# A change to a kernel

A Trainium2 kernel in Tile. Each change is traced through the code before it is run; then its result is given, and at the end why.

## The inputs

From the reference program:

~~~python
kernel_name = 'mk_recurrent_d2_jaxref_r8_9585d6'
~~~

The reference program's inputs, by name, type and shape:

~~~text
L0_attn_x: float32 [4, 512, 128]
L0_attn_Wq: float32 [128, 1024]
L0_attn_Wk: float32 [128, 1024]
L0_attn_Wv: float32 [128, 1024]
L0_attn_Wo: float32 [1024, 128]
L0_attn_betas: float32 [1, 16, 1, 64]
L0_attn_memory0: float32 [1, 16, 64, 64]
L0_attn_z0: float32 [1, 16, 1, 64]
L0_ffn_Wr: float32 [128, 8]
L0_ffn_Wg: float32 [8, 128, 64]
L0_ffn_Wu: float32 [8, 128, 64]
L0_ffn_Wd: float32 [8, 64, 128]
L0_ffn_Sg: float32 [128, 128]
L0_ffn_Su: float32 [128, 128]
L0_ffn_Sd: float32 [128, 128]
L0_ffn_expert_bias: float32 [8]
L1_attn_Wq: float32 [128, 128]
L1_attn_bq: float32 [128]
L1_attn_Wk: float32 [128, 128]
L1_attn_bk: float32 [128]
L1_attn_Wv: float32 [128, 128]
L1_attn_bv: float32 [128]
L1_attn_Wo: float32 [128, 128]
L1_attn_bo: float32 [128]
L1_attn_phase_modulators: float32 [16, 16]
L1_attn_interference_weights: float32 [16]
L1_ffn_wg1: float32 [128, 32]
L1_ffn_bg1: float32 [32]
L1_ffn_wg2: float32 [32, 8]
L1_ffn_w_in: float32 [8, 128, 256]
L1_ffn_w_out: float32 [8, 256, 128]
~~~

## The kernel

This version passes the check below. Parts that the changes do not touch are left out, as marked.

~~~python
import math
from contextlib import ExitStack
from types import SimpleNamespace
import numpy as np
import concourse.bass as bass
import concourse.tile as tile
from concourse import bass_isa, mybir
from concourse.masks import make_identity
from concourse._compat import with_exitstack
F32 = mybir.dt.float32
I32 = mybir.dt.int32
BF16 = mybir.dt.bfloat16
# ... lines 13 to 15 left out
AX = mybir.AxisListType
PSUM = bass.MemoryType.PSUM
P = 128
B, S, D = 4, 512, 128
# ... lines 20 to 23 left out
SUM_MIN, SUM_MAX = 1e-25, 1e30
# ... lines 25 to 27 left out
H1, D1, WL = 16, 8, 16
WC = 8
KERR = 2.7e-18 * 1000000.0
SCALE1 = 1.0 / math.sqrt(D1)
COS_IS_ONE = 2.0**-13
A = 0.325
LIMIT = 0.65
# ... lines 35 to 41 left out
def channel_weights():
    s = LIMIT * np.cos((np.arange(161) + 0.5) * np.pi / 161)
    a = (1 - np.cos((np.arange(81) + 0.5) * np.pi / 81)) / 2
    parts = [np.exp(f * A * s) for f in (1, 2, 3)] + [s * s, s, np.ones_like(s)]
    c = np.linalg.lstsq(np.stack(parts, 1), np.exp(np.outer(s, a)), rcond=1e-15)[0]
    return np.polynomial.chebyshev.chebfit(2 * a - 1, c.T, POLY).T
def bc(ap, axis, n):
    shape = list(ap.shape)
    return ap.unsqueeze(axis).to_broadcast(shape[:axis] + [n] + shape[axis:])
class Kernel:
    def __init__(self, ctx, tc, ins, out):
        self.ctx, self.tc, self.nc, self.i, self.out = ctx, tc, tc.nc, ins, out
    def tiles_of(self, x, n):
        b, g, p = n // 4, (n // 2) % 2, n % 2
        return x[b].rearrange("(g q p t) d -> g p q t d", g=2, q=32, p=2, t=4)[g, p]
# ... lines 57 to 98 left out
    def load_memory(self, pool):
# ... lines 100 to 107 left out
        for p in range(2):
            half = slice(p * 64, p * 64 + 64)
# ... lines 110 to 114 left out
        for a in range(2):
            half = self.cap[a * 64 : a * 64 + 64, a, :]
# ... lines 117 to 121 left out
    def load_memory_any(self, pool):
# ... lines 123 to 126 left out
        for p in range(2):
            half = slice(p * 64, p * 64 + 64)
# ... lines 129 to 133 left out
        for p in range(2):
            half = self.mask[p * 64 : p * 64 + 64, :]
# ... lines 136 to 159 left out
    def load_second(self, pool):
        nc, i = self.nc, self.i
        self.w1, self.b1, self.wt, self.bt = {}, {}, {}, {}
        for w in ("q", "k", "v"):
# ... lines 164 to 174 left out
            if w != "v":
                self.b1[w] = pool.tile([P, 1], F32, name=f"l1b{w}")
                nc.gpsimd.dma_start(out=self.b1[w], in_=i[f"L1_attn_b{w}"].unsqueeze(1))
        self.b1["o"] = pool.tile([P, D], F32, name="l1bo")
# ... lines 179 to 190 left out
        self.wo_rep = pool.tile([P, 4, D], F32, name="wo_rep")
        nc.gpsimd.memset(self.wo_rep, 0.0)
        wo = i["L1_attn_Wo"].rearrange("(q u d) f -> q d u f", u=4, q=4)
        for q in range(4):
            for o in range(2):
                rows = slice(o * 64 + q * WL, o * 64 + (q + 1) * WL)
# ... lines 197 to 237 left out
    def mm1(self, *args, **kw):
        return self.pin(self.nc.tensor.matmul(*args, **kw))
    def act1(self, *args, **kw):
        return self.pin(self.nc.scalar.activation(*args, **kw))
    def vec1(self, ins):
        return self.pin(ins)
# ... lines 244 to 247 left out
        for at in range(0, 96, 32):
# ... lines 249 to 263 left out
    def norm_ffn0(self, layer):
# ... lines 265 to 267 left out
        with tc.tile_pool(name=f"f0_{layer}", bufs=1) as pool, tc.tile_pool(
            name=f"f0p_{layer}", bufs=1, space=PSUM
        ) as psum:
# ... lines 271 to 280 left out
            def sums(b):
                self.norm_sums(pool, mv, layer, range(b * 4, b * 4 + 4))
# ... lines 283 to 327 left out
                at = pool.tile([P, 4, 2, NE], F32, name=name("at", b), tag="at", bufs=2)
# ... lines 329 to 332 left out
            def weights(b):
# ... lines 334 to 336 left out
                left, parts = at[:, :, 0], self.parts0[b % 2]
# ... lines 338 to 391 left out
            late = None
            for b in range(B):
                for j in range(NE // 2):
# ... lines 395 to 413 left out
                    late = b, j, h, self.wd[:, j, :]
# ... lines 415 to 417 left out
    def attn0(self, xnT, g0, stack, psum, between):
        nc, tc = self.nc, self.tc
        halves = [slice(0, 64), slice(64, 128)]
        self.sums0 = self.late.tile([P, 2, 2, 4], F32, name="sums0")
        nc.vector.memset(self.sums0, 1.0)
        pool = stack.enter_context(tc.tile_pool(name="a0", bufs=2))
        drams = stack.enter_context(
            tc.tile_pool(name="a0d", bufs=2, space=bass.MemoryType.DRAM)
# ... lines 426 to 439 left out
        def project(h):
            if h >= 2 * B:
                return []
            qkv[h] = dst = [
                pool.tile([P, 32, 64], F32, name=f"pj{h}_{wi}", tag=f"pj{wi}")
                for wi in range(2)
            ]
            vd[h] = drams.tile([2, P * 16, DK], F32, name=f"vd{h}", tag="vd")
            def chunk_v(p, k):
                ps = narrow(f"pv{h}_{p}_{k}")
                self.mm1(
                    ps, lhsT=xnT[h // 2][:, h % 2 * 2 + p, :],
                    rhs=self.wqkv[2][:, k * S : (k + 1) * S], start=True, stop=True,
                )
                t = pool.tile([P, S], F32, name=f"vt{h}_{p}_{k}", tag="vt")
                self.act1(t, ps, AF.Copy)
                nc.sync.dma_start(
                    out=vd[h][p].rearrange("(q k c) d -> k q (c d)", k=2, c=8)[k], in_=t
                )
            def chunk(wi, cq):
                ps = narrow(f"pp{h}_{wi}_{cq}").rearrange("p (c k) -> p c k", c=4)
                for c4 in range(4):
                    c = cq * 4 + c4
                    for p in range(2):
                        self.mm1(
                            ps[halves[p], c4, :],
                            lhsT=self.wqkv[wi][:, c * 64 : c * 64 + 64],
                            rhs=xnT[h // 2][:, h % 2 * 2 + p, :], start=True, stop=True,
                        )
                view = dst[wi].rearrange("d k (t c) -> d (k t) c", c=16)
                self.act1(
                    view[:, :, cq * 4 : cq * 4 + 4], ps.rearrange("d c k -> d k c"), AF.Copy
                )
            qk = [(lambda wi=wi, cq=cq: chunk(wi, cq)) for wi in (1, 0) for cq in range(4)]
            v = [(lambda p=p, k=k: chunk_v(p, k)) for p in range(2) for k in range(2)]
            return v + qk if h else qk[:4] + v + qk[4:]
# ... lines 476 to 555 left out
        def update(n):
            old = self.mz[(n % 8 + 1) % 2 + 1 if n % 8 else 0]
            new = self.mz[n % 2 + 1]
# ... lines 559 to 566 left out
            for p in range(2):
                half = halves[p]
# ... lines 569 to 573 left out
            for p in range(2):
                half = halves[p]
# ... lines 576 to 580 left out
        def attend(n):
# ... lines 582 to 590 left out
            sums = pool.tile([P, 2, 4], F32, name=f"rd{n}", tag="rd")
# ... lines 592 to 614 left out
        def output(h):
            ps = wide(f"po{h}")
            for c in range(16):
                for p in range(2):
                    self.mm1(
                        ps[:, p, 0:D], lhsT=attT[h][halves[p], c].rearrange("v s x -> v (s x)"),
                        rhs=self.wo[halves[p], c, :],
                        start=(c == 0), stop=(c == 15),
                    )
            two = slice(h * 2, h * 2 + 2)
            gate = g0[h // 2][:, h % 2 * 2 : h % 2 * 2 + 2, :]
            sg = pool.tile([P, 2, D], F32, name=f"sg{h}", tag="sg")
            self.vec1(nc.vector.tensor_tensor(sg, ps[:, :, 0:D], gate, ALU.mult))
            nc.gpsimd.tensor_add(self.x[:, two, :], self.x[:, two, :], sg)
# ... lines 629 to 645 left out
        for n in range(nseg):
# ... lines 647 to 650 left out
            more = nxt and not last(n + 1)
# ... lines 652 to 687 left out
    def begin_ffn1(self, pool, psum, layer):
# ... lines 689 to 701 left out
        def sums(b):
            self.norm_sums(pool, mv, layer, range(b * 4, b * 4 + 4))
# ... lines 704 to 739 left out
            at = pool.tile([P, 4, 2, NE], F32, name=name("at", b), tag="at", bufs=2)
# ... lines 741 to 775 left out
    def ffn1(self, first, between):
        late = None
        for b in range(B):
            for e in range(NE):
# ... lines 780 to 784 left out
                late = b, e
        first.down(*late)
    def gate1(self, pool, acc, name):
        t = pool.tile([P, 4, D], F32, name=f"th{name}", tag="pr1", bufs=2)
# ... lines 789 to 806 left out
    def chebyshev(self, pool, a2, name):
        nc = self.nc
        rows, n = a2.shape
# ... lines 810 to 818 left out
    def heads1(self, pool, keep):
        nc = self.nc
        of = {}
# ... lines 822 to 840 left out
        for at in range(0, P, 32):
            rows = slice(at, at + 32)
            nc.vector.tensor_scalar_mul(
                self.count[rows, 3], of[D1][rows], SCALE1**2 * (1.0 if at == 96 else 2.0)
            )
        return of
    def mixing1(self, pool, keep, of):
        nc = self.nc
        w = channel_weights()
        self.to_den = keep.tile([P, 2, 4, 4, WL], F32, name="to_den")
        self.to_mix = keep.tile([P, 2, 2, 4, 32], F32, name="to_mix")
        nc.gpsimd.memset(self.to_mix, 0.0)
# ... lines 853 to 862 left out
        a2 = pool.tile([P, H1 * WL], F32, name="a2")
        nc.vector.tensor_scalar_mul(a2, self.scl.rearrange("p h w -> p (h w)"), 2.0 / SCALE1)
        t = self.chebyshev(pool, a2, "hw")
        for x in range(2):
            own = pool.tile([P, POLY + 1], F32, name=f"own{x}")
            for j in range(3):
                sel = pool.tile([P, 1], F32, name=f"sel{x}_{j}")
# ... lines 870 to 876 left out
            acc = pool.tile([P, H1 * WL], F32, name=f"acc_{x}")
# ... lines 878 to 882 left out
            nc.vector.tensor_tensor(
                self.to_den[:, x], acc.rearrange("p (q u w) -> p u q w", u=4, q=4),
                bc(bc(of[32], 1, 4), 3, WL), ALU.mult,
# ... lines 886 to 895 left out
        for k in range(POLY + 1):
            nc.vector.tensor_tensor(
                part if k else c, bc(cw[:, :, k], 2, 2), bc(t[:, k], 1, 6), ALU.mult
# ... lines 899 to 902 left out
        for x in range(2):
            for j in range(3):
                ch = pool.tile([P, 2, 4], F32, name=f"ch{x}_{j}")
                nc.vector.tensor_tensor(
                    ch, bc(c[:, 3 * x + j], 2, 4), bc(of[WL], 1, 2), ALU.mult
                )
                nc.vector.tensor_copy(
                    self.to_mix[:, x, :, :, 9 * j : 9 * j + D1], bc(ch, 3, D1)
                )
    def begin1(self):
        nc, keep = self.nc, self.keep1
        self.bounds = keep.tile([P, 2 * B * H1 + 2], F32, name="bounds")
        self.feat = keep.tile([P, 16, ROWS1 + P], F32, name="feat")
        nc.gpsimd.memset(self.feat[:, :, ROWS1 - 1 : ROWS1], 1.0)
        self.sets1 = []
        for k in range(2):
            strip = keep.tile([P, 4, H1, STRIP], F32, name=f"strip{k}")
            nc.gpsimd.memset(strip, 0.0)
            nc.gpsimd.memset(strip[:, :, :, 26:27], 1.0)
            lin = keep.tile([P, 2, 4, 4, 32], F32, name=f"lin{k}")
            nc.gpsimd.memset(lin, 0.0)
            self.sets1.append((strip, lin))
        self.rows1 = keep.tile([P, 4, S], F32, name="rows1")
        nc.gpsimd.memset(self.rows1[64:65], 1.0)
        self.rows2 = keep.tile([P, 4, S], F32, name="rows2")
        self.now1, self.banks1, self.inv1, self.prod1 = {}, {}, {}, {}
    def prepare1(self, b, xnT, psum, tag):
        nc, pool, toks = self.nc, self.a1q, xnT[b]
        strip, lin = self.sets1[b % 2]
        norms = self.bounds[:, 0 : 2 * B * H1].rearrange("p (a b h) -> p a b h", a=2, b=B)
        now = self.now1[b] = {"strip": strip, "lin": lin}
        def tokens(w):
            def pe():
                ps = psum.tile([P, 4, D], F32, name=f"pt{w}{b}", tag=tag[0], bufs=tag[1])
                for k in range(4):
                    self.mm1(
                        ps[:, k, :], lhsT=toks[:, k, :], rhs=self.wt[w],
                        start=True, stop=True,
                    )
                return ps
            def rest(ps):
                if w == "v":
                    self.vec1(nc.vector.tensor_tensor(
                        strip[:, :, :, 18:26], ps.rearrange("p k (h d) -> p k h d", d=D1),
                        bc(self.bt[w].rearrange("p (h d) -> p h d", d=D1), 1, 4), ALU.add,
                    ))
                    return
                twice = pool.tile([P, 4 * H1, 2 * D1], F32, name=f"tok{w}{b}", tag="tok")
                t = twice[:, :, 0:D1]
                self.vec1(nc.vector.tensor_tensor(
                    t.rearrange("p (k h) d -> p k h d", k=4),
                    ps.rearrange("p k (h d) -> p k h d", d=D1),
                    bc(self.bt[w].rearrange("p (h d) -> p h d", d=D1), 1, 4), ALU.add,
                ))
                sq = pool.tile([P, 4 * H1, D1], F32, name=f"tsq{w}{b}", tag="tsq")
                nc.gpsimd.tensor_mul(sq, t, t)
                now["squares" + w] = sq
                if w == "q":
                    return
                fours = "p (g r) d -> p g r d"
                nc.gpsimd.tensor_copy(
                    self.feat[:, :, 0:32].rearrange("p g (r d) -> p g r d", r=4),
                    t.rearrange(fours, r=4),
                )
                nc.gpsimd.tensor_copy(
                    self.feat[:, :, 32:64], sq.rearrange("p (g r) d -> p g (r d)", r=4)
                )
                nc.gpsimd.tensor_copy(twice[:, :, D1 : 2 * D1], t)
                for d in range(1, 5):
                    at = ROWS1 + 32 * (d - 1)
                    nc.gpsimd.tensor_mul(
                        self.feat[:, :, at : at + 32].rearrange("p g (r d) -> p g r d", r=4),
                        t.rearrange("p (g r) d -> p g r d", r=4),
                        twice[:, :, d : d + D1].rearrange("p (g r) d -> p g r d", r=4),
                    )
            return pe, rest
        def sizes(w):
            def rest(_):
                size = pool.tile([P, 4, H1], F32, name=f"size{w}{b}", tag="size")
                self.vec1(nc.vector.tensor_reduce(
                    size.rearrange("p k h -> p (k h)"), now["squares" + w], AX.X, ALU.add
                ))
                self.vec1(nc.vector.tensor_reduce(
                    norms[:, int(w == "k"), b], size.rearrange("p k h -> p h k"), AX.X, ALU.max
                ))
            return (lambda: None), rest
        def project(w):
            def pe():
# ... lines 991 to 999 stand in the diff
                    )
                    for k in range(2):
                        nc.sync.dma_start(out=dram[:, k * D1 : (k + 1) * D1, :], in_=t)
                dram = now["parts" + w] = self.a1d.tile(
                    [H1, 2, 4, D1, S], BF16, name=f"{w}d{b}", tag=f"{w}d"
                )
                for k in range(3):
                    part = pool.tile([P, S], BF16, name=f"part{w}{b}_{k}", tag=f"part{k}")
                    nc.gpsimd.tensor_copy(part, t)
                    if k < 2:
                        left = pool.tile([P, S], F32, name=f"left{w}{b}_{k}", tag="left", bufs=2)
                        nc.gpsimd.tensor_sub(left, t, part)
                        t = left
                    for x in range(2):
# ... lines 1014 to 1020 stand in the diff
                for x, (at, rows) in enumerate(((0, ROWS1), (ROWS1, P))):
                    for k in range(4):
                        self.mm1(
                            ps[:rows, x], lhsT=self.feat[:, k * 4 + m, at : at + rows],
                            rhs=strip[:, k, 4 * m : 4 * m + 4, 18:27],
                            start=(k == 0), stop=(k == 3),
                        )
                return ps
            def rest(ps):
                for slot in range(3):
                    self.vec1(nc.vector.tensor_tensor(
                        lin[:ROWS1, 0, m, :, 9 * slot : 9 * slot + 9], ps[:ROWS1, 0],
                        bc(self.count[:ROWS1, slot], 2, 9), ALU.mult,
                    ))
                self.vec1(nc.vector.tensor_tensor(
                    lin[:, 1, m, :, 0:9], ps[:, 1], bc(self.count[:, 3], 2, 9), ALU.mult
# ... lines 1037 to 1044 stand in the diff
        nc, now = self.nc, self.now1[b]
        for w in ("q", "k"):
            src = now["parts" + w].rearrange("(r m) x i d s -> m x r (i d) s", m=4)[m]
            for x in range(2):
                t = self.a1q.tile([P, S], BF16, name=f"{w}{x}_{b}_{m}", tag=f"{w}{x}", bufs=3)
                nc.sync.dma_start(out=t, in_=src[x])
                now[w, x, m] = t
    def features1(self, b, m):
        nc = self.nc
        src = self.now1[b]["dram"].rearrange("(r m) j s -> m r j s", m=4)[m]
        one, two = self.rows1[:, m], self.rows2[:, m]
# ... lines 1056 to 1058 left out
        other = self.a1q.tile([P, S], F32, name=f"other{b}_{m}", tag="other", bufs=1)
        for d in range(1, 5):
            rows = slice(d * 32 - 32, d * 32)
            nc.sync.dma_start(out=two[rows], in_=src[:, d : d + D1])
            nc.sync.dma_start(out=other[rows], in_=src[:, 0:D1])
        nc.gpsimd.tensor_mul(two, two, other)
    def bank1(self, b, m):
        now, psum = self.now1[b], self.a1p
        def pe():
            ps = psum.tile([P, S], F32, name=f"b1_{b}_{m}", tag="mix", bufs=2)
            for x, (rows, t) in enumerate(((ROWS1, self.rows1), (P, self.rows2))):
                self.mm1(
                    ps, lhsT=now["lin"][:rows, x, m].rearrange("p r d -> p (r d)"),
# ... lines 1072 to 1082 stand in the diff
            ps = psum.tile([P, S], F32, name=f"den{b}_{mm}", tag="mix", bufs=2)
            for x in range(2):
                for o in range(2):
                    m = 2 * mm + o
                    self.mm1(
                        ps[o * 64 : o * 64 + 64],
                        lhsT=self.to_den[:, x, m].rearrange("p q w -> p (q w)"),
                        rhs=self.banks1[b, m, x], start=(x == 0), stop=(x == 1),
# ... lines 1091 to 1099 stand in the diff
        def pe():
            out = []
            for o in range(2):
                ps = psum.tile([P, S], F32, name=f"mix{b}_{mm}_{x}_{o}", tag="mix", bufs=2)
                rows = slice(o * 64, o * 64 + 64)
                self.mm1(
                    ps, lhsT=self.to_mix[rows, x, mm].rearrange("p q r -> p (q r)"),
                    rhs=self.inv1[b, mm][rows], start=True, stop=True,
                )
                out.append(ps)
            return out
        def rest(out):
            for o in range(2):
                m = 2 * mm + o
                t = self.a1.tile([P, S], F32, name=f"pr{b}_{m}_{x}", tag=f"pr{x}", bufs=4 - 2 * x)
                self.vec1(self.nc.vector.tensor_mul(t, self.banks1[b, m, x], out[o]))
                if x == 0:
                    self.prod1[b, m] = t
                else:
                    self.nc.gpsimd.tensor_add(self.prod1[b, m], self.prod1[b, m], t)
        return pe, rest
    def output1(self, b, g1):
        nc, psum = self.nc, self.a1p
        def pe():
            po = psum.tile([P, 4, D], F32, name=f"po1_{b}", tag="mix", bufs=2)
            for k in range(4):
                for m in range(4):
                    self.mm1(
                        po[:, k, :], lhsT=self.prod1[b, m][:, k * P : (k + 1) * P],
                        rhs=self.wo_rep[:, m], start=(m == 0), stop=(m == 3),
                    )
            return po
        def rest(po):
            y = self.a1.tile([P, 4, D], F32, name=f"y{b}", tag="pr1", bufs=2)
            self.vec1(nc.vector.tensor_tensor(y, po, bc(self.b1["o"], 1, 4), ALU.add))
            nc.gpsimd.tensor_mul(y, y, g1[b])
            nc.gpsimd.tensor_add(y, y, self.x[:, b * 4 : b * 4 + 4, :])
# ... lines 1137 to 1142 stand in the diff
        with tc.tile_pool(name="a1", bufs=2) as self.a1, tc.tile_pool(
            name="a1p", bufs=1, space=PSUM
        ) as self.a1p:
            pool, psum = self.a1, self.a1p
            def scores(i):
                b, m, k = i // 16, i // 4 % 4, i % 4
                now = self.now1[b]
                out = [
                    psum.tile([P, 2, S], F32, name=f"s{i}_{pair}", tag="s", bufs=2)
                    for pair in range(2)
                ]
                for x in range(2):
                    for r in range(4):
                        rows = slice(r * 32, r * 32 + 32)
                        self.mm1(
                            out[r // 2][:, r % 2],
                            lhsT=now["k", x, m][rows, k * P : (k + 1) * P],
                            rhs=now["q", x, m][rows], start=(x == 0), stop=(x == 1),
                        )
                return out
            def function(i, f, src):
                out = []
                for pair in range(2):
                    t = pool.tile([P, 2, S], F32, name=f"e{f}_{i}_{pair}", tag=f"e{f}", bufs=4)
                    if f == 0:
                        self.act1(t, src[pair], AF.Exp, scale=SCALE1 * A)
# ... lines 1169 to 1174 left out
            def over_keys(i, f, ex):
                b, m, k = i // 16, i // 4 % 4, i % 4
                if k == 0 and f == 0:
                    self.acc = psum.tile([P, S], F32, name=f"acc{b}_{m}", tag="acc")
                at = 18 - 9 * f
                for r in range(4):
                    self.mm1(
                        self.acc[r * 32 : r * 32 + 32],
                        lhsT=self.now1[b]["strip"][:, k, m * 4 + r, at : at + 32],
                        rhs=ex[r // 2][:, r % 2],
                        start=(k == 0 and f == 0), stop=(k == 3 and f == 2),
                    )
            def bank0(i):
                t = pool.tile([P, S], F32, name=f"bank0_{i}", tag="bank0", bufs=3)
# ... lines 1189 to 1211 stand in the diff
                    self.gate1(pool, g1[b], b)
                if t % 4 == 2:
                    m = t // 4 + 2
                    if b + m // 4 < B:
                        self.operands1(b + m // 4, m % 4)
                if t == 0:
# ... lines 1218 to 1270 stand in the diff
        with tc.tile_pool(name="a0c", bufs=2) as pool, tc.tile_pool(
            name="a0cp", bufs=2, space=PSUM
        ) as psum:
            nc.scalar.activation(self.gate, self.gate, AF.Sigmoid)
            vone = []
            for k in range(3):
                t = pool.tile([P, 4, 2, DK + 1], F32, name=f"vone{k}", bufs=1)
                nc.gpsimd.memset(t[:, :, :, DK : DK + 1], 1.0)
                vone.append(t)
            n_seg = 0
            for b in range(B):
                mz = self.mz0
                for g in range(2):
                    qT, kT, vT, sqT = self.project0_any(pool, psum, xnT, b, g)
                    attT = pool.tile([P, 4, 4, P], F32, name=f"attT{b}_{g}", tag="attT")
                    for s in range(4):
                        mz = self.segment0_any(
                            pool, psum, f"{b}_{g}_{s}", s, qT, kT, vT, sqT, attT, mz,
# ... lines 1289 to 1291 left out
                    cols = attT.rearrange("v s h (r c) -> v (s h r) c", c=16)
                    for p in range(2):
                        n, half = b * 4 + g * 2 + p, slice(p * 64, p * 64 + 64)
                        po = psum.tile([P, D], F32, name=f"po{n}", tag="proj")
                        for c in range(16):
                            nc.tensor.matmul(
                                po, lhsT=cols[half, :, c], rhs=self.wo[half, c, :],
                                start=(c == 0), stop=(c == 15),
                            )
                        sg = pool.tile([P, D], F32, name=f"sg{n}", tag="sg")
                        nc.vector.tensor_mul(sg, po, g0[b][:, g * 2 + p, :])
                        nc.vector.tensor_add(self.x[:, n, :], self.x[:, n, :], sg)
    def project0_any(self, pool, psum, xnT, b, g):
        nc = self.nc
        outs = []
        for wi, w in enumerate(self.wqkv):
            dst = pool.tile([P, 32, 64], F32, name=f"pj{b}_{g}_{wi}", tag=f"pj{wi}")
            view = dst.rearrange("d k (t c) -> d (k t) c", c=16)
            for cq in range(4):
                ps = psum.tile([P, 4, P], F32, name=f"pp{b}_{g}_{wi}_{cq}", tag="proj")
# ... lines 1312 to 1326 left out
        sq = pool.tile([P, 32, 64], F32, name=f"sq{b}_{g}", tag="sq")
# ... lines 1328 to 1331 left out
    def segment0_any(self, pool, psum, name, s, qT, kT, vT, sqT, attT, mz, vone, last):
        nc = self.nc
        halves = [slice(0, 64), slice(64, 128)]
# ... lines 1335 to 1342 left out
        nc.vector.scalar_tensor_tensor(
            pr, sc, 1.0 / math.sqrt(DK), bc(self.mask, 1, 8), ALU.mult, ALU.add
        )
        nmx = pool.tile([P, 8], F32, name=f"nmx{name}", tag="nmx")
        nc.vector.tensor_reduce(nmx, pr, AX.X, ALU.max, negate=True)
        nc.vector.tensor_add(pr, pr, bc(nmx, 2, 64))
        nc.scalar.activation(pr, pr, AF.Exp)
        den = pool.tile([P, 8], F32, name=f"den{name}", tag="den")
        nc.vector.tensor_reduce(den, pr, AX.X, ALU.add)
        nc.vector.reciprocal(den, den)
        nc.vector.tensor_mul(pr, pr, bc(den, 2, 64))
# ... lines 1354 to 1374 left out
        for p in range(2):
            mm = psum.tile([P, 4, DK + 1], F32, name=f"mm{name}_{p}", tag=f"m{p}", bufs=1)
            for hp in range(4):
                for a in range(2):
                    nc.tensor.matmul(
                        mm[halves[a], hp, :], lhsT=sqT[halves[p], s * 8 + 2 * hp + a, :],
                        rhs=mz[halves[p], hp, a, :], start=True, stop=True,
                    )
            rm = pool.tile([P, 4], F32, name=f"rm{name}_{p}", tag="rm")
            nc.vector.reciprocal(rm, mm[:, :, DK])
            nc.vector.tensor_mul(t2[:, :, p, :], mm[:, :, 0:DK], bc(rm, 2, DK))
        if not last:
            new = pool.tile([P, 4, 2, DK + 1], F32, name=f"mz{name}", tag="mz")
            for a in range(2):
                mu = psum.tile([P, 4, DK + 1], F32, name=f"mu{name}_{a}", tag=f"m{a}", bufs=1)
# ... lines 1390 to 1395 left out
                nc.vector.tensor_add(new[:, :, a, :], mz[:, :, a, :], mu)
        else:
            new = None
# ... lines 1399 to 1426 left out
    def project1_any(self, xnT, keep):
        nc, tc = self.nc, self.tc
        self.qk = {}
        with tc.tile_pool(name="p1", bufs=1) as pool, tc.tile_pool(
            name="p1p", bufs=1, space=PSUM
        ) as psum:
            for w in ("q", "k"):
                t = keep.tile([P, 4, NT, P], F32, name=f"l1{w}T")
                for u in range(4):
                    for b in range(B):
                        ps = psum.tile([P, 4, P], F32, name=f"pq{w}_{u}_{b}", tag="pq", bufs=4)
# ... lines 1438 to 1441 left out
                        nc.scalar.activation(
                            t[:, u, b * 4 : b * 4 + 4, :], ps, AF.Identity,
                            bias=self.b1[w][:, u : u + 1],
                        )
                self.qk[w] = t
            self.v = keep.tile([P, NT, D], F32, name="l1v")
            for b in range(B):
                ps = psum.tile([P, 4, D], F32, name=f"pv1_{b}", tag="pv", bufs=2)
# ... lines 1450 to 1454 left out
                nc.vector.tensor_tensor(
                    self.v[:, b * 4 : b * 4 + 4, :], ps, bc(self.bv, 1, 4), ALU.add
                )
    def attn1_any(self, g1):
        nc, tc = self.nc, self.tc
        tag = "c"
        with tc.tile_pool(name=f"a1{tag}", bufs=2) as pool, tc.tile_pool(
            name=f"a1p{tag}", bufs=2, space=PSUM
        ) as psum:
            for b in range(B):
                for qt in range(4):
                    n = b * 4 + qt
                    comb = pool.tile([P, D], F32, name=f"comb{tag}{n}", tag="comb")
                    for h in range(H1):
                        self.head1(pool, psum, f"{tag}{n}_{h}", n, b, h, comb)
# ... lines 1470 to 1473 left out
                    po = psum.tile([P, D], F32, name=f"po1{tag}{n}", tag="o")
                    nc.tensor.matmul(po, lhsT=cT, rhs=self.w1["o"], start=True, stop=True)
                    y = pool.tile([P, D], F32, name=f"y{tag}{n}", tag="y")
                    nc.vector.tensor_tensor(y, po, self.b1["o"], ALU.add)
                    nc.gpsimd.tensor_mul(y, y, g1[b][:, qt, :])
                    nc.gpsimd.tensor_add(y, y, self.x[:, n, :])
                    nc.sync.dma_start(out=self.tiles_of(self.out, n), in_=y)
    def head1(self, pool, psum, name, n, b, h, comb):
        nc = self.nc
        u, rows = h // 4, slice((h % 4) * 32, (h % 4) * 32 + D1)
        ps = psum.tile([P, S], F32, name=f"s{name}", tag="s")
        nc.tensor.matmul(
            ps, lhsT=self.qk["q"][rows, u, n, :],
            rhs=self.qk["k"][rows, u, b * 4 : b * 4 + 4, :], start=True, stop=True,
        )
        acc = pool.tile([P, S], F32, name=f"acc{name}", tag="acc")
        for w0 in range(0, WL, WC):
            part = f"{name}_{w0}"
            ex = pool.tile([P, WC, S], F32, name=f"ex{part}", tag="ex", bufs=3)
            den = pool.tile([P, WC], F32, name=f"den{part}", tag="den")
            scl = self.scl[:, h, w0 : w0 + WC]
            nc.vector.tensor_tensor(ex, bc(ps, 1, WC), bc(scl, 2, S), ALU.mult)
            tu = pool.tile([P, WC, S], F32, name=f"tu{part}", tag="tu", bufs=1)
            tm = pool.tile([P, WC, S], F32, name=f"tm{part}", tag="tm", bufs=1)
# ... lines 1498 to 1503 left out
            nc.vector.tensor_reduce(nmx, ex, AX.X, ALU.max, negate=True)
            for w in range(WC):
                nc.scalar.activation(
                    ex[:, w, :], ex[:, w, :], AF.Exp, bias=nmx[:, w : w + 1],
                    accum_out=den[:, w : w + 1],
                )
            nc.vector.reciprocal(den, den)
            nc.vector.tensor_mul(den, den, self.iw[:, w0 : w0 + WC])
            for w in range(WC):
                if w0 + w == 0:
                    nc.vector.tensor_scalar_mul(acc, ex[:, w, :], den[:, w : w + 1])
                else:
                    nc.vector.scalar_tensor_tensor(
                        acc, ex[:, w, :], den[:, w : w + 1], acc, ALU.mult, ALU.add
# ... lines 1518 to 1531 left out
    def run(self):
# ... lines 1533 to 1545 left out
        self.x = self.top.tile([P, NT, D], F32, name="x")
        late = self.late = ctx.enter_context(tc.tile_pool(name="late", bufs=1))
        with tc.tile_pool(name="wf1", bufs=1) as wf1, tc.tile_pool(name="f1", bufs=1) as f1:
            stack = ExitStack()
            w0 = stack.enter_context(tc.tile_pool(name="w0", bufs=1))
            with tc.tile_pool(name="wf0", bufs=1) as wf0:
# ... lines 1552 to 1554 left out
            self.load_second(late)
            self.load_experts(wf1)
            with tc.tile_pool(name="ap", bufs=1, space=PSUM) as psum:
                first = self.begin_ffn1(f1, psum, 1)
                left = self.attn0(xnT, g0, stack, psum, {
                    18: [(first.sums, 0)], 19: [(first.sums, 1)],
# ... lines 1561 to 1566 left out
                second, prep = ExitStack(), []
                def begin():
                    stack.close()
                    keep, a1q, dram, mx = (
                        tc.tile_pool(name="a1k", bufs=1, side="right"),
                        tc.tile_pool(name="a1q", bufs=1, side="right"),
                        tc.tile_pool(name="a1d", bufs=2, space=bass.MemoryType.DRAM),
                        tc.tile_pool(name="mx", bufs=1, side="right"),
                    )
                    self.keep1, self.a1q, self.a1d = map(second.enter_context, (keep, a1q, dram))
                    self.begin1()
                    self.mx1 = mixing.enter_context(mx)
# ... lines 1579 to 1586 stand in the diff
                    (0, 4): [(first.sums, 3)], (0, 5): [(first.scale, 2, 4), (first.normed, 2)],
                    (0, 6): [(first.turned, 2), (first.normed, 3)],
                    (0, 7): [(first.turned, 3), (first.hidden, 2)],
                    (1, 0): [(first.hidden, 3)], (1, 1): [(first.logits, 2), (first.logits, 3)],
                    (1, 2): [(first.chosen, 2)], (1, 4): [(first.chosen, 3)],
                }
                for k in range(11):
                    between[1 + (5 + k) // NE, (5 + k) % NE] = [(prepare,)]
                self.ffn1(first, between)
                self.scales1(self.mx1, late)
                self.mixing1(self.mx1, late, self.of1)
                mixing.close()
        flag = self.attn1(first.xnT, first.acc)
        second.close()
        over = nc.values_load(flag[0:1, 0:1], min_val=0, max_val=1)
        with tc.If(over > 0):
            self.run_any()
    def run_any(self):
        tc = self.tc
        with tc.tile_pool(name="wf1c", bufs=1) as wf1:
            self.load_experts(wf1)
            with tc.tile_pool(name="w0c", bufs=1) as w0:
# ... lines 1609 to 1612 left out
            with tc.tile_pool(name="f1c", bufs=1) as pool, tc.tile_pool(
                name="f1cp", bufs=1, space=PSUM
            ) as psum:
                first = self.begin_ffn1(pool, psum, 3)
                for b in range(B):
                    first.sums(b)
                first.scale(0, B)
                for b in range(B):
# ... lines 1621 to 1623 left out
                for b in range(B):
                    self.gate1(pool, first.acc[b], f"c{b}")
        with tc.tile_pool(name="keep", bufs=1) as keep:
            with tc.tile_pool(name="l2c", bufs=1) as pool:
                self.load_second_any(pool, keep)
                self.project1_any(first.xnT, keep)
# ... lines 1630 to 1634 left out
def kernel(**inputs):
# ... lines 1636 to 1640 left out
    for name in inputs:
        a = _np.ascontiguousarray(inputs[name])
        arrays[f"in_{name}_dram"] = a
        args[name] = nc.dram_tensor(
# ... lines 1645 to 1654 left out
~~~

## The check

Each version is built for the chip and then run in the instruction-level simulator with its race detector on. The run must end, and the outputs must be finite and agree with the reference within bounds. A version can fail by a data race, a semaphore race, a deadlock, NaN or inf, wrong values, a read of memory that it has not written, or a refusal by the build. The simulator fills memory that was never written with NaN and refuses most reads of bytes that still belong to an earlier tile. Tile gives a tile its slot at its first write; tiles of one tag take their slots in the order in which the code first writes them, while other ready work may be reordered; a deadlock over slots is found when the kernel is built. The race detector takes semaphore waits and drains, with what follows from them, as order. Queue order serves between TensorE's matmuls and transposes, except in the row-tile case below; on another engine it does not order a compute instruction's write after an earlier compute instruction's read, whatever the distance. It also counts as data races, when nothing orders them, two engines on one PSUM bank and 32-partition quadrant, reads included; two matmuls from different row tiles of one tiling mode into one bank and quadrant; and two Pool instructions in which different Q7 cores both read or both write the same 16 partitions, the cores being counted from each operand's start partition. A wait on an engine's compute instruction covers its earlier compute instructions. Most reads of SBUF or PSUM bytes last written under another tensor's name are refused, padding included.

## Change 1, to the kernel above

~~~diff
--- before.py
+++ after.py
@@ -991,9 +991,11 @@
                 ps = psum.tile([P, S], F32, name=f"pj{w}{b}", tag=tag[0], bufs=tag[1])
                 self.mm1(ps, lhsT=self.w1[w], rhs=toks, start=True, stop=True)
                 return ps
-            def rest(ps):
+            def evict(ps):
                 t = pool.tile([P, S], F32, name=f"{w}T{b}", tag="qT")
                 self.act1(t, ps, AF.Identity, bias=self.b1[w])
+                return t
+            def rest(t):
                 if w == "q":
                     dram = now["dram"] = self.a1d.tile(
                         [H1, 2 * D1, S], F32, name=f"qd{b}", tag="qd"
@@ -1014,7 +1016,7 @@
                         for i, pair in enumerate(MEET[x]):
                             if pair[w == "k"] == k:
                                 nc.sync.dma_start(out=dram[:, x, i], in_=part)
-            return pe, rest
+            return pe, rest, evict
         def forms(m):
             def pe():
                 ps = psum.tile([P, 2, 4, 9], F32, name=f"pl{b}_{m}", tag=tag[0], bufs=tag[1])
@@ -1037,8 +1039,8 @@
                 ))
             return pe, rest
         return {
-            0: tokens("k"), 2: tokens("v"), 3: project("k"), 4: project("q"), 5: forms(0),
-            6: forms(1), 7: sizes("k"), 11: forms(2), 12: forms(3), 13: tokens("q"),
+            0: tokens("k"), 1: tokens("v"), 2: project("k"), 3: project("q"), 5: forms(0),
+            7: forms(1), 8: sizes("k"), 10: forms(2), 11: forms(3), 13: tokens("q"),
             15: sizes("q"),
         }
     def operands1(self, b, m):
@@ -1072,11 +1074,11 @@
                     rhs=t[:rows, m], start=(x == 0), stop=(x == 1),
                 )
             return ps
-        def rest(ps):
+        def evict(ps):
             t = self.a1.tile([P, S], F32, name=f"bank1_{b}_{m}", tag="bank1", bufs=3)
             self.act1(t, ps, AF.Copy)
             self.banks1[b, m, 1] = t
-        return pe, rest
+        return pe, (lambda _: None), evict
     def sums1(self, b, mm):
         psum = self.a1p
         def pe():
@@ -1091,9 +1093,11 @@
                     )
             return ps
         def rest(ps):
-            t = self.a1.tile([P, S], F32, name=f"inv{b}_{mm}", tag="inv", bufs=1)
-            self.vec1(self.nc.vector.reciprocal(t, ps))
-            self.inv1[b, mm] = t
+            t = self.inv1[b, mm] = self.a1.tile([P, S], F32, name=f"inv{b}_{mm}", tag="inv", bufs=1)
+            def inverse(half):
+                self.vec1(self.nc.vector.reciprocal(t[:, half], ps[:, half]))
+            inverse(slice(0, S // 2))
+            return lambda: inverse(slice(S // 2, S))
         return pe, rest
     def quotients1(self, b, mm, x):
         psum = self.a1p
@@ -1137,6 +1141,84 @@
             for k in range(4):
                 nc.sync.dma_start(out=self.tiles_of(self.out, b * 4 + k), in_=y[:, k])
         return pe, rest
+    def large1(self, flag):
+        nc, keep, bounds, nb = self.nc, self.a1, self.bounds, 2 * B * H1
+        nc.vector.tensor_reduce(bounds[:, nb : nb + 1], self.sums0[:, 0], AX.XY, ALU.max)
+        nc.vector.tensor_reduce(
+            bounds[:, nb + 1 : nb + 2], self.sums0[:, 1], AX.XY, ALU.min, negate=True
+        )
+        every = keep.tile([P, nb + 2], F32, name="every")
+        nc.gpsimd.partition_all_reduce(every, bounds, P, bass_isa.ReduceOp.max)
+        big = keep.tile([P, B * H1], F32, name="big")
+        nc.vector.tensor_mul(big, every[:, 0 : B * H1], every[:, B * H1 : nb])
+        most = keep.tile([P, 1], F32, name="most")
+        nc.vector.tensor_reduce(most, big, AX.X, ALU.max)
+        bad = keep.tile([P, 3], F32, name="bad")
+        nc.vector.tensor_scalar(bad[:, 0:1], most, (LIMIT / SCALE1) ** 2, None, ALU.is_gt)
+        nc.vector.tensor_scalar(bad[:, 1:2], every[:, nb : nb + 1], SUM_MAX, None, ALU.is_gt)
+        nc.vector.tensor_scalar(
+            bad[:, 2:3], every[:, nb + 1 : nb + 2], -SUM_MIN, None, ALU.is_gt
+        )
+        nc.vector.tensor_reduce(most, bad, AX.X, ALU.max)
+        nc.vector.tensor_copy(flag, most)
+    def end1(self, b, g1):
+        nc, pool, psum = self.nc, self.a1, self.a1p
+        v = nc.vector
+        y = pool.tile([P, 4, D], F32, name="ye", tag="pr1", bufs=2)
+        x = self.x[:, b * 4 : b * 4 + 4, :]
+        nc.gpsimd.tensor_mul(y, g1[b], bc(self.b1["o"], 1, 4))
+        nc.gpsimd.tensor_add(y, y, x)
+        den = psum.tile([P, 4, P], F32, name="dene", tag="prep")
+        inv = pool.tile([P, 4, P], F32, name="inve", tag="inv", bufs=1)
+        out = [psum.tile([P, 2, S], F32, name=f"oute{k}", tag="s", bufs=2) for k in range(2)]
+        mixed, prods = {}, {}
+        def cols(k):
+            return slice(k * P, (k + 1) * P)
+        def sums(k):
+            for x in range(2):
+                for o in range(2):
+                    self.mm1(
+                        den[o * 64 : o * 64 + 64, k],
+                        lhsT=self.to_den[:, x, 2 + o].rearrange("p q w -> p (q w)"),
+                        rhs=self.banks1[b, 2 + o, x][:, cols(k)], start=(x == 0), stop=(x == 1),
+                    )
+            self.vec1(v.reciprocal(inv[:, k], den[:, k]))
+        def mix(k):
+            ps = [
+                psum.tile([P, 2, P], F32, name=f"mixe{k}_{o}", tag="mix", bufs=2)
+                for o in range(2)
+            ]
+            t = prods[k] = pool.tile([P, 2, 2, P], F32, name=f"pre{k}", tag="pr0", bufs=4)
+            for x in range(2):
+                for o in range(2):
+                    rows = slice(o * 64, o * 64 + 64)
+                    self.mm1(
+                        ps[o][:, x], lhsT=self.to_mix[rows, x, 1].rearrange("p q r -> p (q r)"),
+                        rhs=inv[rows, k], start=True, stop=True,
+                    )
+            for x in range(2):
+                for o in range(2):
+                    self.vec1(v.tensor_mul(
+                        t[:, x, o], self.banks1[b, 2 + o, x][:, cols(k)], ps[o][:, x]
+                    ))
+        def output(k):
+            po, t = out[k // 2][:, k % 2, 0:D], prods[k]
+            parts = [(self.prod1[b, m][:, cols(k)], m) for m in range(2)]
+            parts += [(t[:, x, o], 2 + o) for x in range(2) for o in range(2)]
+            for j, (lhsT, m) in enumerate(parts):
+                self.mm1(
+                    po, lhsT=lhsT, rhs=self.wo_rep[:, m], start=(j == 0),
+                    stop=(j == len(parts) - 1),
+                )
+            r = pool.tile([P, D], F32, name=f"re{k}", tag="re", bufs=2)
+            self.vec1(v.tensor_mul(r, po, g1[b][:, k]))
+            self.vec1(v.tensor_add(r, r, y[:, k]))
+            nc.sync.dma_start(out=self.tiles_of(self.out, b * 4 + k), in_=r)
+        for f, k in (
+            (sums, 0), (sums, 1), (mix, 0), (sums, 2), (mix, 1), (output, 0), (sums, 3), (mix, 2),
+            (output, 1), (mix, 3), (output, 2), (output, 3),
+        ):
+            f(k)
     def attn1(self, xnT, g1):
         nc, tc = self.nc, self.tc
         flag = self.late.tile([P, 1], I32, name="flag")
@@ -1189,23 +1271,25 @@
                 self.vec1(nc.vector.tensor_copy(t, self.acc))
                 self.banks1[(i - 4) // 16, (i - 4) // 4 % 4, 0] = t
             def mixing(b, t):
-                if t in (1, 3, 5, 9) and b == 0:
+                if t in (1, 5, 6, 9) and b == 0:
                     return None
                 return {
-                    1: lambda: self.sums1(b - 1, 1), 3: lambda: self.quotients1(b - 1, 1, 0),
-                    5: lambda: self.quotients1(b - 1, 1, 1), 9: lambda: self.output1(b - 1, g1),
-                    7: lambda: self.bank1(b, 0), 8: lambda: self.bank1(b, 1),
-                    10: lambda: self.sums1(b, 0), 12: lambda: self.quotients1(b, 0, 0),
-                    13: lambda: self.bank1(b, 2), 14: lambda: self.quotients1(b, 0, 1),
+                    1: lambda: self.sums1(b - 1, 1), 5: lambda: self.quotients1(b - 1, 1, 0),
+                    6: lambda: self.quotients1(b - 1, 1, 1), 9: lambda: self.output1(b - 1, g1),
+                    4: lambda: self.bank1(b, 0), 8: lambda: self.bank1(b, 1),
+                    10: lambda: self.sums1(b, 0), 13: lambda: self.quotients1(b, 0, 0),
+                    12: lambda: self.bank1(b, 2), 14: lambda: self.quotients1(b, 0, 1),
                     15: lambda: self.bank1(b, 3),
                 }.get(t, lambda: None)()
+            def evicted(waiting):
+                return [(rest, evict[0](ps) if evict else ps) for ps, rest, *evict in waiting]
             n = B * 16
             for m in range(2):
                 self.operands1(0, m)
             first = function(0, 0, scores(0))
             second = function(0, 1, first)
             third = function(0, 2, (first, second))
-            waiting, prep = [], {}
+            waiting, late, prep = [], [], {}
             for i in range(n):
                 b, t = i // 16, i % 16
                 if t == 2:
@@ -1218,53 +1302,32 @@
                     prep = self.prepare1(b + 1, xnT, psum, ("prep", 1)) if b + 1 < B else {}
                     for m in range(4):
                         self.features1(b, m)
+                if b == B - 1 and t == 3:
+                    self.large1(flag)
                 nxt = i + 1 < n
                 if nxt:
                     e0 = scores(i + 1)
                 if t % 4 == 0 and i:
                     bank0(i)
+                ready = evicted(waiting)
                 chunks = [c for c in (mixing(b, t), prep.get(t)) if c]
                 if t % 4 == 0:
-                    new = [(rest, pe()) for pe, rest in chunks]
+                    waiting = [(pe(), *more) for pe, *more in chunks]
                 for f, e in enumerate((first, second, third)):
                     over_keys(i, f, e)
                 if t % 4:
-                    new = [(rest, pe()) for pe, rest in chunks]
+                    waiting = [(pe(), *more) for pe, *more in chunks]
                 if nxt:
                     e0 = function(i + 1, 0, e0)
-                for rest, ps in waiting:
-                    rest(ps)
+                for f in late:
+                    f()
+                late = [f for f in [rest(x) for rest, x in ready] if f]
                 if nxt:
                     e1 = function(i + 1, 1, e0)
                     first, second, third = e0, e1, function(i + 1, 2, (e0, e1))
-                waiting = new
+            evicted(waiting)
             bank0(n)
-            for rest, ps in waiting:
-                rest(ps)
-            for pe, rest in (
-                self.sums1(B - 1, 1), self.quotients1(B - 1, 1, 0),
-                self.quotients1(B - 1, 1, 1), self.output1(B - 1, g1),
-            ):
-                rest(pe())
-            keep, bounds, nb = pool, self.bounds, 2 * B * H1
-            nc.vector.tensor_reduce(bounds[:, nb : nb + 1], self.sums0[:, 0], AX.XY, ALU.max)
-            nc.vector.tensor_reduce(
-                bounds[:, nb + 1 : nb + 2], self.sums0[:, 1], AX.XY, ALU.min, negate=True
-            )
-            every = keep.tile([P, nb + 2], F32, name="every")
-            nc.gpsimd.partition_all_reduce(every, bounds, P, bass_isa.ReduceOp.max)
-            big = keep.tile([P, B * H1], F32, name="big")
-            nc.vector.tensor_mul(big, every[:, 0 : B * H1], every[:, B * H1 : nb])
-            most = keep.tile([P, 1], F32, name="most")
-            nc.vector.tensor_reduce(most, big, AX.X, ALU.max)
-            bad = keep.tile([P, 3], F32, name="bad")
-            nc.vector.tensor_scalar(bad[:, 0:1], most, (LIMIT / SCALE1) ** 2, None, ALU.is_gt)
-            nc.vector.tensor_scalar(bad[:, 1:2], every[:, nb : nb + 1], SUM_MAX, None, ALU.is_gt)
-            nc.vector.tensor_scalar(
-                bad[:, 2:3], every[:, nb + 1 : nb + 2], -SUM_MIN, None, ALU.is_gt
-            )
-            nc.vector.tensor_reduce(most, bad, AX.X, ALU.max)
-            nc.vector.tensor_copy(flag, most)
+            self.end1(B - 1, g1)
         return flag
     def attn0_any(self, xnT, g0):
         nc, tc = self.nc, self.tc
@@ -1579,8 +1642,9 @@
                     self.of1 = self.heads1(self.mx1, late)
                     prep.extend(self.prepare1(0, first.xnT, psum, ("t", 2)).values())
                 def prepare():
-                    pe, rest = prep.pop(0)
-                    rest(pe())
+                    pe, rest, *evict = prep.pop(0)
+                    ps = pe()
+                    rest(evict[0](ps) if evict else ps)
                 mixing = ExitStack()
                 between = {
                     (0, 1): [(left[0],)], (0, 2): [(left[1],), (begin,)], (0, 3): [(first.sums, 2)],
~~~

### Trace

1. Hunks in order.
- project: `rest(ps)` splits into `evict(ps)` (ACT, tag qT) and `rest(t)`.
- Prep table: keys move to 0, 1, 2, 3, 5, 7, 8, 10, 11, 13, 15 (PSUM tag prep or t).
- bank1: the ACT copy becomes `evict`, and the rest is empty (tags mix, bank1).
- sums1: the reciprocal is split in two halves, and the second half is returned as a late call (tag inv).
- New `large1` (bounds, every, big, most, bad, flag) and `end1` (tags pr1, prep, inv, s, mix, pr0, re).
- attn1: mixing keys move, `evicted` and `late` are added, the tail is replaced.
- run: `prepare` unpacks an optional evict.

2. Are the tuples unpacked consistently? Items are `(pe(), *more)` with `more` being rest or rest, evict. `evicted` unpacks `ps, rest, *evict` and yields `(rest, x)`. bank1 returns `pe, (lambda _: None), evict`, so x is None there and is unused. Only the sums1 rest returns something callable; the other printed rests return None, and `if f` drops them. In run, `pe, rest, *evict = prep.pop(0)` fits both forms, and the table has 11 entries for `range(11)`. In project, `t = left` rebinds a parameter of rest, which is legal.

3. Is prep (1 slot) ever caught in a cycle? At t=1 the matmuls of `tokens("v")` are coded before the vector read of `tokens("k")`. The PE must therefore wait for a DVE instruction that comes later in the code. That DVE instruction needs only the t=0 matmuls and the tok slot, neither of which depends on the waiting PE work. ACT's `function(i + 1, 0, e0)` needs `scores(i + 1)`, already coded ahead on the PE. No edge returns. The same holds at t=2 and t=11. At t=3 `evicted` precedes the pe of project q, so the k bank is freed earlier in the code. The body of `pin` is left out; the printed dependencies contain no cycle.

4. qT has one slot in a1q. The k tile is written at t=3, and its readers (gpsimd copy and first subtraction) are coded in the t=3 rest. The q tile is written at the t=4 evict. The gpsimd work needs the part slots, whose DMAs were issued earlier, and nothing from the ACT work behind the evict. The ACT wait ends.

5. Do the prep values arrive before use? `tokens("v")` writes strip at t=2, and `forms(0)` reads 18:27 at t=5. The feat writes come at t=1. The squares of k are written at t=1 and read by the `sizes("k")` rest at t=9; `tokens("q")` rewrites tsq at t=14, later. q sizes have their rest at t=0 of the next batch, and the next k squares come at t=1. Set b+1 has parity opposite to the set being read in over_keys and bank1. All in order.

6. mix has two slots. Middle batch:
- t=1 den(b-1,1); halves read at t=2 and t=3.
- t=4 bank1(b,0), evicted at t=5 before the t=5 pe.
- t=5 takes two tiles; t=6 takes two more, while the vector reads of the first two are coded later in t=6. Those reads need only banks and pr0 slots, so the PE waits on DVE alone.
- t=8 bank1, t=9 output, t=10 den, halves at t=11 and t=12.
- t=12 bank1, evicted at t=13; t=13 two, t=14 two, t=15 bank1.

Each wait runs from PE to DVE or ACT work whose inputs were issued earlier.

7. Is inv complete when a quotient reads it? inv(b,0) gets columns 0–255 at t=11 and 256–511 at t=12, and quotients read it at t=13. inv(b-1,1) is filled at t=2 and t=3 and read at t=5 and t=6. One slot suffices: the next inv is first written at t=11, after t=6, and the following one at t=2, after t=14.

8. bank1 has three slots. Writes fall at t=5, 9, 13 and t=0 of the next batch. (b,0) and (b,1) are last read by the x=1 rest at t=15; (b,2) and (b,3) by the rest at t=7. At t=0 the write of (b,3) finds (b,2) live and two freed. At t=5 the third slot is free; at t=9 the t=7 releases are coded already. bank0: writes at 4, 8, 12, 0; last x=0 reads at t=14 and t=6. Three slots suffice. Python keys: `banks1[b, 3, 1]` is set at t=0 and used at t=1.

9. bank1(b,0) now runs at t=4. `features1` for b is coded at t=0 and lin was finished in the previous batch. Tracked dependencies order them. `rows1` was last read at t=15 of the previous batch.

10. Does `large1` at i=51 see all bounds? The last norms write is the rest of `sizes("q")` for b=3, coded at i=48. prep is empty for the last batch, so nothing writes bounds afterwards. sums0 comes from attn0. Its columns nb and nb+1 are written just before the all-reduce. The Pool instructions printed in this loop start at partition 0 and cover full tiles, so core assignment agrees; the function lines are left out. The Trainium skill warns that consecutive Pool instructions are no barrier between cores; producers and consumers here are tile accesses for which Tile emits waits.

11. Last trip, i=63: `late` ends empty, waiting holds bank1(3,3), and the bare `evicted(waiting)` writes `banks1[3, 3, 1]`. `bank0(n)` sets index (60//16, 60//4%4) = (3, 3). So end1 has all its banks.

12. end1 den: [P,4,P] is exactly 2 KiB, one bank. In sums(k), o=0 writes quadrants 0–1 and o=1 quadrants 2–3. The x=0 start matmuls clear only those quadrants' bits, as the PSUM page of the Trainium skill states, and x=1 adds on set bits. sums(k+1) clears bits again, but bits only; column k is finished. DVE reading column k while the PE writes k+1 in that bank is a collision candidate; it is one tensor across two engines, which Tile serialises by bank.

13. mix(k): row tile 0 writes `ps[0]`, row tile 64 writes `ps[1]`, separate tiles and so separate banks. x=0 and x=1 share one row tile. pr0 has four slots: prod1[3,0] and [3,1] stay live, leaving two. pre0, pre1, then output(0) precedes mix(2) and output(1) precedes mix(3), so two are enough. Had mix(2) come before output(0), the PE order would have been the thing to test; it does not.

14. output(k): `out[k // 2][:, k % 2, 0:D]` puts each k in its own bank. Six matmuls accumulate prod1 for m=0,1 and both x for m=2,3, equal to the removed add followed by one matmul. The result po·g + (g·b + x) equals (po + b)·g + x. gate1 for b=3 ran at t=2. Every vector instruction has one PSUM input; gpsimd touches SBUF only. pr1 and inv slots free through earlier code.

15. Space: only re is new, 2 × 512 B per partition; PSUM tags total 4+1+2+1 = 8 banks as before. The SBUF total cannot be formed.

16. Weighing: no fault was followed to a failure. The riskiest access is the DVE read of den column k beside PE writes in the same bank, closed by `den` being one tile whose bank accesses Tile serialises. The remaining doubt lies in unseen pinning and SBUF space. Forecast: it passes.

Verdict before the run: it passes the check (chance of passing: 83 in 100).

### Result

The version passed the check.

## Why change 1 passed

A near version failed with a data race:

~~~text
PsumBankConflict: PSUM bank conflict (core 0): PE WRITE(mixe0_9085) and the earlier PE WRITE(mixe0_9085) both use PSUM bank 6, partitions 0-31, and nothing orders them: the earlier instruction is PE instruction #4725 and engine PE is only synchronized with PE instructions through #4720. PSUM collision: two Tensor Engine matmuls from different row tiles (stationary operands at SBUF partitions 0 and 64, tiling mode 64x128) write the same PSUM bank quadrant (partitions 0-127 and 0-127) without ordering. The PE array runs different row tiles of one tiling mode concurrently; on trn2 this is NRT error 1004 (PSUM_COLLISION) at 4 or more fp32 columns per matmul and silently wrong sums at 1-2 columns [cut]
~~~

From that version to this one:

~~~diff
--- before.py
+++ after.py
@@ -1185,5 +1185,8 @@
             self.vec1(v.reciprocal(inv[:, k], den[:, k]))
         def mix(k):
-            ps = psum.tile([P, 2, 2, P], F32, name=f"mixe{k}", tag="mix", bufs=2)
+            ps = [
+                psum.tile([P, 2, P], F32, name=f"mixe{k}_{o}", tag="mix", bufs=2)
+                for o in range(2)
+            ]
             t = prods[k] = pool.tile([P, 2, 2, P], F32, name=f"pre{k}", tag="pr0", bufs=4)
             for x in range(2):
@@ -1191,5 +1194,5 @@
                     rows = slice(o * 64, o * 64 + 64)
                     self.mm1(
-                        ps[:, x, o], lhsT=self.to_mix[rows, x, 1].rearrange("p q r -> p (q r)"),
+                        ps[o][:, x], lhsT=self.to_mix[rows, x, 1].rearrange("p q r -> p (q r)"),
                         rhs=inv[rows, k], start=True, stop=True,
                     )
@@ -1197,5 +1200,5 @@
                 for o in range(2):
                     self.vec1(v.tensor_mul(
-                        t[:, x, o], self.banks1[b, 2 + o, x][:, cols(k)], ps[:, x, o]
+                        t[:, x, o], self.banks1[b, 2 + o, x][:, cols(k)], ps[o][:, x]
                     ))
         def output(k):
~~~

`mix(k)` was the place most easily broken. Its matmuls take `rows = slice(o * 64, o * 64 + 64)` of `to_mix` and `inv`, so o=0 and o=1 run in row tiles 0 and 64, and both write all 128 partitions. Queue order on the PE does not separate different row tiles of one tiling mode.

The near version put all four products in one `[P, 2, 2, P]` tile: 4 × 128 × 4 B = 2048 B, exactly one bank. Its message names `mixe0`, bank 6, stationary operands at partitions 0 and 64 in mode 64x128, with no order between them. It does not say which `x` values; the pair is one matmul of each `o`.

The passing version allocates one `[P, 2, P]` tile per `o` and writes `ps[o][:, x]`. PSUM tiles are padded to a bank, so the two row tiles never share one. The two matmuls inside a tile have the same `o`, hence the same row tile. `quotients1` already allocated one `ps` per `o`.

The deciding rule is the PSUM page's ban on different row tiles accessing one bank at once; the message repeats it. The page measured it on trn2 as error 1004, or silently wrong sums at 1-2 columns. Each matmul here has 128 columns, so 1004 is likely for the near version; not run on a chip.

The trace in hindsight. The forecast was right. Step 13 decided it: "separate tiles and so separate banks" is exactly what the near version lacked. Step 16 ranked the DVE read of `den` beside PE writes as the riskiest access; step 12 had closed that through Tile's bank tracking, and the run agrees.

No step that the result turns on is false. Step 14's "Every vector instruction has one PSUM input" should say at most one: `v.tensor_add(r, r, y[:, k])` reads only SBUF. Recounted: the PSUM total of 8 banks, the 11 prep entries, i=51 and i=48, and the pr0 order in `end1`, where `output(0)` precedes `mix(2)`.

Step 3 left the body of `pin` open and step 10 the left-out lines of `function`. Step 15 could not form the SBUF total. The pass settles that the build found space and no slot deadlock, and that no race was reported.

To carry over. When matmuls whose operands start at different SBUF partitions (here 0 and 64) are regrouped into new PSUM tiles, check that no two row tiles of one tiling mode write one bank and quadrant with nothing ordering them; giving each row tile its own PSUM tile, as here, is one cure.
